# A change to a kernel

A Trainium2 kernel in raw Bass. Each change is traced through the code before it is run; then its result is given, and at the end why.

## The inputs

From the reference program:

~~~python
kernel_name = 'mk_seq_postln_d1_jaxref_r8_047b36'
_drawn_inputs = setup_inputs
def setup_inputs(seed: int=0):
    np.random.seed(seed)
    _w = jnp.asarray
    def _L0_attn_setup():
        import jax, jax.numpy as jnp
        import numpy as np
        B, T, C = (4, 256, 128)
        NH = 16
        HS = C // NH
        key = jax.random.key(seed)
        k1, k2, k3, k4, k5 = jax.random.split(key, 5)
        s_in = 1.0 / np.sqrt(C)
        x = jax.random.normal(k1, (B, T, C), dtype=jnp.float32)
        w_attn = jax.random.normal(k2, (C, 3 * C), dtype=jnp.float32) * s_in
        b_attn = jnp.zeros((3 * C,), dtype=jnp.float32)
        w_proj = jax.random.normal(k3, (C, C), dtype=jnp.float32) * s_in
        b_proj = jnp.zeros((C,), dtype=jnp.float32)
        return {'x': x, 'w_attn': w_attn, 'b_attn': b_attn, 'w_proj': w_proj, 'b_proj': b_proj}
    _L0_attn_in = _L0_attn_setup()
    def _L0_ffn_setup():
        import jax, jax.numpy as jnp
        import numpy as np
        DIM = 128
        def _reference_tuple_inner(x, W_r, W_k, W_v, mu_r, mu_k):
            B, T, C = x.shape
            x_prev = jnp.concatenate([jnp.zeros((B, 1, C), x.dtype), x[:, :-1, :]], axis=1)
            xr = mu_r * x + (1.0 - mu_r) * x_prev
            xk = mu_k * x + (1.0 - mu_k) * x_prev
            r = jax.nn.sigmoid(jnp.einsum('btc,dc->btd', xr, W_r))
            k = jnp.einsum('btc,dc->btd', xk, W_k)
            k_act = jnp.square(jax.nn.relu(k))
            out = r * jnp.einsum('btc,dc->btd', k_act, W_v)
            new_state = x[:, -1, :]
            return (out, new_state)
        key = jax.random.key(seed)
        ks = jax.random.split(key, 6)
        B, T, C = (8, 256, DIM)
        x = jax.random.normal(ks[0], (B, T, C), dtype=jnp.float32)
        s = 1.0 / np.sqrt(C)
        W_r = jax.random.uniform(ks[1], (C, C), jnp.float32, -s, s)
        W_k = jax.random.uniform(ks[2], (C, C), jnp.float32, -s, s)
        W_v = jax.random.uniform(ks[3], (C, C), jnp.float32, -s, s)
        mu_r = jax.random.uniform(ks[4], (C,), jnp.float32)
        mu_k = jax.random.uniform(ks[5], (C,), jnp.float32)
        return {'x': x, 'W_r': W_r, 'W_k': W_k, 'W_v': W_v, 'mu_r': mu_r, 'mu_k': mu_k}
    _L0_ffn_in = _L0_ffn_setup()
    _d = {'L0_attn_x': _L0_attn_in['x'], 'L0_attn_w_attn': _L0_attn_in['w_attn'], 'L0_attn_b_attn': _L0_attn_in['b_attn'], 'L0_attn_w_proj': _L0_attn_in['w_proj'], 'L0_attn_b_proj': _L0_attn_in['b_proj'], 'L0_ffn_W_r': _L0_ffn_in['W_r'], 'L0_ffn_W_k': _L0_ffn_in['W_k'], 'L0_ffn_W_v': _L0_ffn_in['W_v'], 'L0_ffn_mu_r': _L0_ffn_in['mu_r'], 'L0_ffn_mu_k': _L0_ffn_in['mu_k']}
    _x0 = _d['L0_attn_x']
    _d['L0_attn_x'] = jax.random.normal(jax.random.fold_in(jax.random.key(seed), 1), (8, 512, 128), dtype=_x0.dtype)
    del _x0
    return _d
def setup_inputs(seed=0):
    import zlib
    import numpy as np
    out = dict(_drawn_inputs(seed))
    spreads = {'L0_attn_b_attn': (0.0, 0.1), 'L0_attn_b_proj': (0.0, 0.1)}
    factors = {'L0_ffn_W_r': 3.02, 'L0_ffn_mu_r': 6.064}
    for name, (base, spread) in spreads.items():
        noise = np.random.default_rng([zlib.crc32(name.encode()), seed]).standard_normal(out[name].shape)
        drawn = base * np.exp(spread * noise) if base else spread * noise
        out[name] = jnp.asarray(drawn.astype(out[name].dtype))
    for name, factor in factors.items():
        out[name] = (out[name] * factor).astype(out[name].dtype)
    return out
~~~

## The kernel

This version passes the check below. Parts that the changes do not touch are left out, as marked.

~~~python
from contextlib import ExitStack
import concourse.bass as bass
from concourse import mybir
F32 = mybir.dt.float32
BF16 = mybir.dt.bfloat16
U32 = mybir.dt.uint32
ALU = mybir.AluOpType
ACT = mybir.ActivationFunctionType
AX_X = mybir.AxisListType.X
P = 128
NB, T, C = 8, 512, 128
NH = 16
HD = C // NH
NT = T // P
HG = 4
SLOTS = NH // HG
SCALE = float(HD) ** -0.5
EPS = 1e-5
LOWEST = -3.4e38
MASKED = -1e30
Q_PARTS = (0, 0, 0, 1, 1, 2)
K_PARTS = (0, 1, 2, 0, 1, 0)
# ... lines 23 to 29 stand in the diff
MX_PAIR = ([(0, 3)], [(0, 2)], [(1, 3)], [(1, 2)], [(0, 1), (1, 1)], [(0, 0), (1, 0)])
EX_FILLS = [[(2 * p + h, t) for h, t in fill] for p in range(HG // 2) for fill in EX_PAIR]
MX_FILLS = [[(2 * p + h, t) for h, t in fill] for p in range(HG // 2) for fill in MX_PAIR]
# ... lines 33 to 53 stand in the diff
        n[SHARED_BANK[name]] += 1
# ... lines 55 to 61 stand in the diff
                at[b, name] = n[SHARED_BANK[name]]
    for name in TAIL_ORDER:
        n[SHARED_BANK[name]] += 1
        at[NB, name] = n[SHARED_BANK[name]]
    return at
SHARED_USES = shared_uses()
LOOP_FROM, LOOP_TO = 2, 6
def shared_use(name, b):
    if isinstance(b, int):
        return SHARED_USES[b, name]
    first = SHARED_USES[LOOP_FROM, name]
    per = SHARED_USES[LOOP_FROM + 1, name] - first
    return (b - LOOP_FROM) * per + first
def wait(eng, sem, value):
    if not isinstance(value, int) or value > 0:
        eng.wait_ge(sem, value)
# ... lines 78 to 81 left out
def block_kernel(nc, x, w_attn, b_attn, w_proj, b_proj, W_r, W_k, W_v, mu_r, mu_k, out):
    with ExitStack() as ctx:
        def sb(name, shape, dt=F32):
            return ctx.enter_context(nc.sbuf_tensor(name, shape, dt))
        def sem(name):
            return ctx.enter_context(nc.semaphore(name))
# ... lines 88 to 108 left out
        x_in = [sb(f"x_in{i}", [P, NT, C]) for i in range(2)]
        x_res = [sb(f"x_res{i}", [P, NT, C]) for i in range(2)]
        xT = sb("xT", [P, T])
        q_part = sb("q_part", [P, 3, T], BF16)
        k_part = sb("k_part", [P, 3, T], BF16)
        q_rest = sb("q_rest", [P, T])
        k_rest = sb("k_rest", [P, T])
# ... lines 116 to 125 stand in the diff
        mix_cur = [sb(f"mix_cur{i}", [P, T]) for i in range(2)]
        mix_prev = [sb(f"mix_prev{i}", [P, T]) for i in range(2)]
        mixT = [sb(f"mixT{i}", [P, T]) for i in range(2)]
        gate = sb("gate", [P, NT, C])
        relu = sb("relu", [P, T])
        kact = sb("kact", [P, T])
# ... lines 132 to 135 left out
        mv = [sb(f"mv{i}", [P, NT, 2]) for i in range(2)]
        var_eps = [sb(f"var_eps{i}", [P, NT]) for i in range(2)]
        rstd = [sb(f"rstd{i}", [P, NT]) for i in range(2)]
        m_max = [sb(f"m_max{i}", [P, NT, HG]) for i in range(2)]
        masked = [sb(f"masked{i}", [P, T]) for i in range(4)]
        m_part = sb("m_part", [P, NT, 2, HG], BF16)
# ... lines 142 to 148 stand in the diff
        ex_ps = [bank_of(f"ex_ps{i}") for i in range(EX_BANKS)]
        pv_ps = bank_of("pv_ps")
        sh_ps = [bank_of(f"sh_ps{i}") for i in range(2)]
        w_in_loaded, w_loaded = sem("w_in_loaded"), sem("w_loaded")
        b_qk_loaded, vecs_loaded = sem("b_qk_loaded"), sem("vecs_loaded")
        xin_loaded = [sem(f"xin_loaded{i}") for i in range(2)]
        xres_loaded = [sem(f"xres_loaded{i}") for i in range(2)]
        consts_g = sem("consts_g")
        mask_ready = sem("mask_ready")
        consts_v = sem("consts_v")
        ones_stacked = [sem(f"ones_stacked{i}") for i in range(2)]
        q_stacked, k_stacked = sem("q_stacked"), sem("k_stacked")
        rows_stacked = sem("rows_stacked")
        mx_full, mx_read = sem("mx_full"), sem("mx_read")
        ex_full, exp_done = sem("ex_full"), sem("exp_done")
# ... lines 164 to 171 stand in the diff
        mid = [sem("q_mid"), sem("k_mid")]
        low = [sem("q_low"), sem("k_low")]
        xres_ready = sem("xres_ready")
        bn = [sem("bn1"), sem("bn2")]
        mean_var = [sem("mean_var1"), sem("mean_var2")]
        var_ready = [sem("var_ready1"), sem("var_ready2")]
        rstd_ready = [sem("rstd_ready1"), sem("rstd_ready2")]
        x1_done, o_done, h2_done = sem("x1_done"), sem("o_done"), sem("h2_done")
        key_shares, mixed = sem("key_shares"), sem("mixed")
        kact_done = sem("kact_done")
        stored = sem("stored")
        passed_v, passed_g, passed_s = sem("passed_v"), sem("passed_g"), sem("passed_s")
# ... lines 184 to 187 left out
        def fixed(b):
            return isinstance(b, int)
        def has_prev(b):
            return not fixed(b) or b >= 1
        def has_next(b):
            return not fixed(b) or b <= NB - 2
# ... lines 194 to 203 left out
        def wait_full(eng, name, b):
            i = SHARED_BANK[name]
            wait(eng, sh_full[i], shared_use(name, b))
            return sh_ps[i], sh_read[i]
        def wait_read(eng, name, b):
            wait(eng, sh_read[SHARED_BANK[name]], shared_use(name, b))
        block = ctx.enter_context(nc.Block())
        @block.sync
        def _(sp):
            def stack(which, part, b, par):
                if part == 0:
                    wait_apart(sp, exp_done, (b - 1) * (SLOTS * EX_UNITS), passed_s)
                st, part_of, sem_of = ((q_st[par], q_part, q_stacked), (k_st[par], k_part, k_stacked))[which]
                wait(sp, (high, mid, low)[part][which], b + 1)
                for band, band_part in enumerate((Q_PARTS, K_PARTS)[which]):
                    if band_part == part:
                        sp.dma_start(st[band * HD:(band + 1) * HD, :, :], part_of[:, part, :]).then_inc(sem_of, 16)
                if which == 0 and part == 0:
                    sp.dma_start(st[MAX_ROW:MAX_ROW + 2, :, :], zero_b[:, :]).then_inc(q_stacked, 16)
# ... lines 223 to 253 stand in the diff
            sp.dma_start(x_in[0][:, :, :], x_d[0]).then_inc(xin_loaded[0], 16)
            sp.dma_start(w_in[:, :], w_attn).then_inc(w_in_loaded, 16)
            sp.dma_start(b_q[:, :], b_attn[0:C].rearrange("(h d a) -> d h a", d=HD, a=1),
                         allow_slow_non_contiguous=True).then_inc(b_qk_loaded, 16)
            sp.dma_start(b_k[:, :], b_attn[C:2 * C].rearrange("(h d a) -> d h a", d=HD, a=1),
# ... lines 259 to 262 left out
            sp.dma_start(b_v[:, :], b_attn[2 * C:3 * C].rearrange("(p a) -> p a", a=1)).then_inc(vecs_loaded, 16)
# ... lines 264 to 266 left out
            sp.wait_ge(consts_g, 5)
            sp.dma_start(k_st[0][MAX_ROW:MAX_ROW + 2, :, :], neg_one[:, :]).then_inc(ones_stacked[0], 16)
# ... lines 269 to 273 left out
            sp.wait_ge(consts_g, 13)
            sp.dma_start(k_st[1][MAX_ROW:MAX_ROW + 2, :, :], neg_one[:, :]).then_inc(ones_stacked[1], 16)
            sp.wait_ge(consts_v, 7)
            stack_maxima(0, 0, 0, -1, "maxT3")
            def body(b, par):
                for g in range(SLOTS):
                    if g == 0:
# ... lines 281 to 319 stand in the diff
        def _(pe):
            mm = pe.matmul
            def bank(name, b):
                i = SHARED_BANK[name]
                wait(pe, sh_read[i], shared_use(name, b) - 1)
                return sh_ps[i], sh_full[i]
            def transpose4(name, b, src):
                ps, full = bank(name, b)
                for t in range(NT):
                    last = pe.transpose(ps[:, t * P:(t + 1) * P], src(t), ident[:, :])
                last.then_inc(full, 1)
            def product4(name, b, lhs, rhs):
                ps, full = bank(name, b)
                for t in range(NT):
                    last = mm(ps[:, t * P:(t + 1) * P], lhs[:, t * P:(t + 1) * P], rhs, start=True, stop=True)
                last.then_inc(full, 1)
            def product(name, b, lhs, rhs):
                ps, full = bank(name, b)
# ... lines 338 to 346 left out
            def values(step_b):
                product4("v", step_b, xT, w_in[:, 2 * C:3 * C])
            def maxima(b, par, g, u):
# ... lines 350 to 353 left out
                ps, at = mx_ps[u % MX_BANKS], 0
                for h, t in MX_FILLS[u]:
                    n, hd, masked = (t + 1) * P, head_of(g, h), len(MX_FILLS[u]) > 1
                    last = mm(ps[:, at:at + n], q_st[par][:, hd, t * P:(t + 1) * P], k_st[par][:, hd, 0:n],
                              start=True, stop=not masked, skip_group_check=True)
                    at += n
                    if masked:
                        last = mm(ps[:, at - P:at], ident_b[:, :], mask_b[:, :],
                                  start=False, stop=True, skip_group_check=True)
                last.then_inc(mx_full, 1)
            def logits(b, par, g, u):
# ... lines 365 to 367 left out
                ps, at = ex_ps[u % EX_BANKS], 0
                for h, t in EX_FILLS[u]:
                    n, hd = T - t * P, head_of(g, h)
                    last = mm(ps[:, at:at + n], k_st[par][:, hd, t * P:(t + 1) * P], q_st[par][:, hd, t * P:T],
# ... lines 372 to 374 left out
            def max_transposed(name, step_b, b, g):
                wait(pe, m_parts, b * SLOTS + (g + 1))
                ps, full = bank(name, step_b)
                for t in range(NT):
                    last = mm(ps[0:2 * HG, t * P:(t + 1) * P], m_part[:, t, :, :], ident_b[:, :],
                              start=True, stop=True)
                last.then_inc(full, 1)
            def weighted_values(b, par, g, t):
                wait(pe, causal, b * (SLOTS * 2 * NT) + (g * 2 * NT + NT + t + 1))
                if t == 0 and g % 2 == 0:
                    wait(pe, yT_done, b * PAIRS + g // 2)
                if t == 0 and g == 0:
                    wait_read(pe, "v", b - 1)
                for h in range(HG):
                    last = mm(pv_ps[h * VW:(h + 1) * VW, t * P:T], vals[par][:, t, head_of(g, h), :],
                              probs[g % 2][:, h, PCOL[t]:PCOL[t] + T - t * P],
                              start=(t == 0 and g % 2 == 0), stop=(t == NT - 1 and g % 2 == 1),
# ... lines 392 to 399 stand in the diff
                transpose4("x1T", step_b, lambda t: x1[:, t, :])
            def ffn_in(step_b, b):
                wait(pe, mixed, b * 2 + 1)
                product("kT", step_b, w_ffnT[:, 1, :], mixT[1][:, :])
            def ffn_gate(step_b, b):
# ... lines 405 to 409 left out
            pe.wait_ge(consts_g, 2)
# ... lines 411 to 416 left out
            ps, full = bank("wT", -1)
            for w in range(3):
                last = pe.transpose(ps[:, w * P:(w + 1) * P], w_ffn[:, w, :], ident[:, :])
            last.then_inc(full, 1)
            pe.wait_ge(consts_v, 4)
            ps, full = bank("bp", -1)
# ... lines 423 to 432 left out
            def body(b, par):
                for g in range(SLOTS):
                    for step in range(STEPS):
# ... lines 436 to 441 left out
                                maxima(b + 1, 1 - par, g - 2, step)
                        if step in PV_AT and exists(b, g - 1):
                            if g:
                                weighted_values(b, par, g - 1, PV_AT[step])
                            else:
# ... lines 447 to 452 stand in the diff
                            elif (g, step) == (0, 6):
                                queries(b)
                            elif (g, step) == (0, 8):
                                keys(b)
# ... lines 457 to 477 stand in the diff
            ffn_out(NB, last_b)
        @block.scalar
        def _(act):
            def copy(name, b, dst, cols=T):
                ps, read = wait_full(act, name, b)
                act.activation(dst, ps[0:dst.shape[0], 0:cols], ACT.Copy).then_inc(read, 1)
            def exps(b, g, u):
                if u == 0:
                    wait(act, pv_done, b * SLOTS + (g - 1))
                wait(act, ex_full, b * (SLOTS * EX_UNITS) + (g * EX_UNITS + u + 1))
                src = ex_ps[u % EX_BANKS][:, :]
                (h, t), *more = EX_FILLS[u]
                if (h + 1, t) in more:
                    src = src.rearrange("p (h q) -> p h q", h=2)
                    dst = probs[g % 2][:, h:h + 2, PCOL[t]:PCOL[t] + T - t * P]
                else:
                    dst = probs[g % 2][:, h, PCOL[t]:PCOL[t] + T]
                act.activation(dst, src, ACT.Exp, scale=SCALE).then_inc(exp_done, 1)
            def max_rows(name, step_b, n):
                wait(act, rows_stacked, n * 16)
# ... lines 498 to 505 stand in the diff
                name, part, _, bias = q_and_k[i]
                wait(act, (q_stacked, k_stacked)[i], b * (Q_DMAS, K_DMAS)[i])
                ps, _ = wait_full(act, name, step_b)
                act.activation(part[:, 0, :], ps[:, :], ACT.Identity, bias=bias[:, 0:1]).then_inc(high[i], 1)
            def mids(i, step_b, b):
                name, part, rest, _ = q_and_k[i]
                wait_read(act, name, step_b)
                act.activation(part[:, 1, :], rest[:, :], ACT.Copy).then_inc(mid[i], 1)
# ... lines 514 to 523 stand in the diff
                ps, read = wait_full(act, "x1T", step_b)
                m = 1 - i // 2
                if i % 2 == 0:
                    act.activation(mix_cur[m][:, :], ps[:, :], ACT.Copy, scale=mu[m][:, 0:1])
                else:
                    act.activation(mix_prev[m][:, 1:T], ps[:, 0:T - 1], ACT.Copy, scale=mu_rest[m][:, 0:1]
                                   ).then_inc(key_shares if i == 1 else read, 1)
            def rectify(step_b):
                ps, read = wait_full(act, "kT", step_b)
                act.activation(relu[:, :], ps[:, :], ACT.Relu).then_inc(read, 1)
            def gates(step_b):
                ps, read = wait_full(act, "r", step_b)
                act.activation(gate[:, :, :], ps[:, :].rearrange("p (t c) -> p t c", t=NT), ACT.Tanh, scale=0.5
                               ).then_inc(read, 1)
# ... lines 538 to 543 left out
            act.wait_ge(consts_g, 12)
            values(-1, 0, 0)
            copy("wT", -1, w_ffnT[:, :, :].rearrange("p w c -> p (w c)"), 3 * C)
            max_rows("maxT3", -1, 0)
            act.wait_ge(consts_g, 16)
            act.wait_ge(consts_v, 6)
            def body(b, par):
                for g in range(SLOTS):
# ... lines 552 to 563 stand in the diff
                            elif (g, step) in ((0, 7), (0, 9)):
                                highs((step - 7) // 2, b, b + 1)
                            elif (g, step) in ((0, 10), (1, 1)):
                                mids(g, b, b + 1)
# ... lines 568 to 582 stand in the diff
            gates(NB)
        @block.vector
        def _(dve):
            def reduce_maxima(b, g, u):
                filled = b * (SLOTS * MX_UNITS) + (g * MX_UNITS + u + 1)
# ... lines 588 to 596 left out
                src = mx_ps[u % MX_BANKS][:, 0:n * heads].rearrange("p (h k) -> p h k", h=heads)
                dve.tensor_reduce(m_max[g % 2][:, t, h:h + heads], src, AX_X, ALU.max).then_inc(mx_read, 1)
            def max_parts(b, g, before, before_b):
                s, m = b * SLOTS + g, m_max[g % 2]
                wait(dve, mx_read, b * (SLOTS * MX_UNITS) + (g + 1) * MX_UNITS)
# ... lines 602 to 605 left out
                dve.tensor_tensor(m_part[:, :, 1, :], m[:, :, :], m_part[:, :, 0, :], ALU.subtract).then_inc(m_parts, 1)
            def rests(i, step_b, b):
                name, part, rest, bias = (("q", q_part, q_rest, b_q), ("k", k_part, k_rest, b_k))[i]
                wait(dve, high[i], b + 1)
                wait(dve, low[i], b)
# ... lines 611 to 626 stand in the diff
                    dve.bn_stats(stats[i][:, t, :], src[:, t, :]).then_inc(bn[i], 1)
                wait_apart(dve, bn[i], b * NT + NT, passed_v)
                for t in range(NT):
                    dve.bn_aggr(mv[i][:, t, :], stats[i][:, t, :]).then_inc(mean_var[i], 1)
            def normed(i, b, src, dst, done):
                wait(dve, rstd_ready[i], b + 1)
                for t in range(NT):
                    dve.tensor_scalar(dst[:, t, :], src[:, t, :], mv[i][:, t, 0:1], rstd[i][:, t:t + 1],
                                      ALU.subtract, ALU.mult).then_inc(done, 1)
            def attention_added(step_b, b, par):
                wait(dve, xres_ready, b + 1)
                wait(dve, x1_done, b * NT)
                ps, read = wait_full(dve, "proj", step_b)
                dve.tensor_tensor(h1[:, :, :], ps[:, :].rearrange("p (t c) -> p t c", t=NT), x_res[par][:, :, :],
                                  ALU.add).then_inc(read, 1)
# ... lines 642 to 647 left out
            def ffn_added(step_b, b):
                wait(dve, o_done, b * NT)
                ps, read = wait_full(dve, "kv", step_b)
                wait_read(dve, "r", step_b)
                dve.scalar_tensor_tensor(out=gated[:, :, :], in0=gate[:, :, :], scalar=1.0,
                                         in1=ps[:, :].rearrange("p (t c) -> p t c", t=NT),
                                         op0=ALU.add, op1=ALU.mult).then_inc(read, 1)
                wait_read(dve, "kv", step_b)
                dve.scalar_tensor_tensor(out=h2[:, :, :], in0=gated[:, :, :], scalar=0.5, in1=x1[:, :, :],
                                         op0=ALU.mult, op1=ALU.add).then_inc(h2_done, 1)
            def ffn_statistics(b):
                wait(dve, h2_done, b + 1)
                statistics(1, b, h2)
            def ffn_normed(b):
                wait(dve, stored, b * 16)
                normed(1, b, h2, o_sb, o_done)
# ... lines 664 to 675 left out
            dve.memset(q_st[1][:, :, :].bitcast(U32), 0).then_inc(consts_v, 1)
            ps, read = wait_full(dve, "bp", -1)
            dve.tensor_tensor(b_out[:, :], ps[:, 0:C], b_o[:, :], ALU.add).then_inc(read, 1)
            dve.wait_ge(mask_ready, 2)
            for g in range(2):
                for u in range(MX_UNITS):
                    reduce_maxima(0, g, u)
                max_parts(0, g, "maxT3" if g else None, -1)
            def body(b, par):
                for g in range(SLOTS):
                    for step in range(STEPS):
                        if exists(b, g + 2):
                            if g < 2:
# ... lines 689 to 714 stand in the diff
                        else:
# ... lines 716 to 726 stand in the diff
            ffn_added(NB, last_b)
            ffn_statistics(last_b)
            ffn_normed(last_b)
        @block.gpsimd
        def _(pool):
            def zero_behind(b, g, pair):
                wait_apart(pool, exp_done, b * (SLOTS * EX_UNITS) + (g * EX_UNITS + 5 * pair + 5), passed_g)
                for t in range(NT):
                    blocks = probs[g % 2][:, 2 * pair:2 * pair + 2, PCOL[t]:PCOL[t] + P]
                    pool.affine_select(out=blocks, in_=blocks, compare_op=ALU.is_ge, fill=0.0, base=0,
                                       pattern=[[0, 2], [1, P]], channel_multiplier=-1).then_inc(causal, 1)
            def lows(b):
                for i, (part, rest) in enumerate(((q_part, q_rest), (k_part, k_rest))):
                    wait(pool, mid[i], b + 1)
                    pool.tensor_tensor(part[:, 2, :], rest[:, :], part[:, 1, :], ALU.subtract).then_inc(low[i], 1)
            def residual_biased(b, par):
                wait(pool, xres_loaded[par], (b // 2 + 1) * 16 if fixed(b) else (b - par) * 8 + 16)
                pool.tensor_tensor(x_res[par][:, :, :], x_res[par][:, :, :],
                                   b_out[:, :].unsqueeze(1).to_broadcast([P, NT, C]), ALU.add).then_inc(xres_ready, 1)
            def deviations(i, b):
                wait(pool, mean_var[i], b * NT + NT)
                wait_apart(pool, (x1_done, o_done)[i], b * NT, passed_g)
                pool.tensor_scalar(var_eps[i][:, :], mv[i][:, :, 1], EPS, None, ALU.add).then_inc(var_ready[i], 1)
                wait(pool, var_ready[i], b + 1)
                pool.tensor_tensor(rstd[i][:, :], var_eps[i][:, :], exponent[:, :], ALU.pow).then_inc(rstd_ready[i], 1)
            def mix(step_b, b):
                if has_prev(b):
                    wait_full(pool, "r", step_b - 1)
                wait(pool, key_shares, b + 1)
                pool.tensor_tensor(mixT[1][:, :], mix_cur[1][:, :], mix_prev[1][:, :], ALU.add).then_inc(mixed, 1)
# ... lines 757 to 765 stand in the diff
            pool.memset(ident[:, :], 0.0).then_inc(consts_g, 1)
            pool.wait_ge(consts_g, 1)
            pool.affine_select(out=ident[:, :], in_=ident[:, :], compare_op=ALU.not_equal, fill=1.0, base=0,
                               pattern=[[-1, P]], channel_multiplier=1).then_inc(consts_g, 1)
            pool.memset(neg_one[:, :], -1.0).then_inc(consts_g, 1)
            pool.memset(zero_b[:, :], 0.0).then_inc(consts_g, 1)
            pool.memset(k_st[0][:, :, :].bitcast(U32), 0).then_inc(consts_g, 1)
            pool.memset(ident_b[:, :], 0.0).then_inc(consts_g, 1)
            pool.wait_ge(consts_g, 6)
            pool.affine_select(out=ident_b[:, :], in_=ident_b[:, :], compare_op=ALU.not_equal, fill=1.0, base=0,
                               pattern=[[-1, P]], channel_multiplier=1).then_inc(consts_g, 1)
            pool.memset(mask_b[:, :], 0.0).then_inc(consts_g, 1)
            pool.wait_ge(consts_g, 8)
            pool.affine_select(out=mask_b[:, :], in_=mask_b[:, :], compare_op=ALU.is_ge, fill=MASKED, base=0,
                               pattern=[[-1, P]], channel_multiplier=1).then_inc(consts_g, 1)
# ... lines 781 to 784 left out
            pool.memset(vals[0][:, :, :, :], 0.0).then_inc(consts_g, 1)
            pool.wait_ge(consts_g, 10)
            ones_column(0)
            lows(0)
            pool.memset(k_st[1][:, :, :].bitcast(U32), 0).then_inc(consts_g, 1)
            pool.memset(vals[1][:, :, :, :], 0.0).then_inc(consts_g, 1)
            pool.wait_ge(consts_g, 14)
            ones_column(1)
            pool.memset(exponent[:, :], -0.5).then_inc(consts_g, 1)
            for i in range(2):
                pool.memset(mix_prev[i][:, 0:1], 0.0).then_inc(consts_g, 1)
            pool.wait_ge(consts_g, 19)
# ... lines 797 to 819 stand in the diff
            deviations(1, last_b)
_INS = ["L0_attn_x", "L0_attn_w_attn", "L0_attn_b_attn", "L0_attn_w_proj", "L0_attn_b_proj",
        "L0_ffn_W_r", "L0_ffn_W_k", "L0_ffn_W_v", "L0_ffn_mu_r", "L0_ffn_mu_k"]
def kernel(**inputs):
# ... lines 824 to 838 left out
~~~

## The check

Each version is built for the chip and then run in the instruction-level simulator with its race detector on. The run must end, and the outputs must be finite and agree with the reference within bounds. A version can fail by a data race, a semaphore race, a deadlock, NaN or inf, wrong values, a read of memory that it has not written, or a refusal by the build. The simulator fills memory that was never written with NaN and refuses most reads of bytes that still belong to an earlier tile.

## Change 1, to the kernel above

~~~diff
--- before.py
+++ after.py
@@ -23,7 +23,6 @@
 MAX_ROW = len(Q_PARTS) * HD
 PAIRS = SLOTS // 2
 VW = 32
-CHUNK = T // 8
 PCOL = (0, 512, 1024, 896)
 PW = 1280
 EX_PAIR = ([(0, 0)], [(0, 1), (0, 3)], [(1, 0)], [(1, 1), (1, 3)], [(0, 2), (1, 2)])
@@ -33,21 +32,21 @@
 EX_UNITS, MX_UNITS = len(EX_FILLS), len(MX_FILLS)
 STEPS = MX_UNITS
 EX_AT = {p * len(MX_PAIR) + i: p * len(EX_PAIR) + i for p in range(HG // 2) for i in range(len(EX_PAIR))}
-PV_AT = {2: 0, 5: 1, 8: 2, 11: 3}
+PV_AT = {2: 0, 4: 1, 6: 2, 8: 3}
 MX_BANKS = 3
 EX_BANKS = 2
 def head_of(g, h):
-    return (g // 2) * 2 * HG + 2 * h + g % 2
+    return h * SLOTS + g
 SHARED_ORDER = (
-    "maxT0 xT q k "
-    "maxT1 "
-    "maxT2 proj v x1T "
-    "maxT3 kT r kv"
+    "maxT0 xT q k Y1 "
+    "ynT maxT1 proj "
+    "x1T maxT2 v Y0 kT "
+    "r maxT3 kv"
 ).split()
 HEAD_ORDER = "xT q k v wT bp maxT3".split()
-TAIL_ORDER = "proj x1T kT r kv".split()
-SHARED_BANK = dict.fromkeys("maxT0 q maxT1 proj x1T kT kv wT".split(), 0) | \
-    dict.fromkeys("xT k maxT2 v maxT3 r bp".split(), 1)
+TAIL_ORDER = "Y1 ynT proj x1T kT r kv".split()
+SHARED_BANK = dict.fromkeys("maxT0 q Y1 maxT1 x1T Y0 r kv wT".split(), 0) | \
+    dict.fromkeys("xT k ynT proj maxT2 v kT maxT3 bp".split(), 1)
 def shared_uses():
     n, at = [0, 0], {}
     for name in HEAD_ORDER:
@@ -55,7 +54,7 @@
         at[-1, name] = n[SHARED_BANK[name]]
     for b in range(NB):
         for name in SHARED_ORDER:
-            prev_missing = b == 0 and name in ("proj", "x1T", "kT", "r", "kv")
+            prev_missing = b == 0 and name in ("Y1", "ynT", "proj", "x1T", "kT", "r", "kv")
             next_missing = b == NB - 1 and name in ("xT", "q", "k", "v", "maxT3")
             if not (prev_missing or next_missing):
                 n[SHARED_BANK[name]] += 1
@@ -116,10 +115,7 @@
         q_st = [sb(f"q_st{i}", [P, NH, T], BF16) for i in range(2)]
         k_st = [sb(f"k_st{i}", [P, NH, T], BF16) for i in range(2)]
         vals = [sb(f"vals{i}", [P, NT, NH, VW]) for i in range(2)]
-        y_raw = sb("y_raw", [P, T])
-        den = sb("den", [P, CHUNK])
-        rden = sb("rden", [P, CHUNK])
-        rden_wide = sb("rden_wide", [P, T])
+        yn = sb("yn", [P, NT, C])
         ynT = sb("ynT", [P, T])
         h1 = sb("h1", [P, NT, C])
         x1 = sb("x1", [P, NT, C])
@@ -142,7 +138,7 @@
         m_rows = sb("m_rows", [2 * HG, T], BF16)
         probs = [sb(f"probs{i}", [P, HG, PW]) for i in range(2)]
         yT = sb("yT", [P, T])
-        rden_d = nc.dram_tensor("rden_scratch", (2, NH, T), F32, kind="Internal").ap()
+        rden = sb("rden", [P, NT, HG, 2])
         def bank_of(name):
             return ctx.enter_context(nc.psum_tensor(name, [P, T], F32))
         mx_ps = [bank_of(f"mx_ps{i}") for i in range(MX_BANKS)]
@@ -164,8 +160,6 @@
         m_hi, m_parts = sem("m_hi"), sem("m_parts")
         causal = sem("causal")
         pv_done, yT_done, rden_done = sem("pv_done"), sem("yT_done"), sem("rden_done")
-        y_moved, den_moved = sem("y_moved"), sem("den_moved")
-        rden_out, rden_in, ynT_done = sem("rden_out"), sem("rden_in"), sem("ynT_done")
         sh_full = [sem(f"sh_full{i}") for i in range(2)]
         sh_read = [sem(f"sh_read{i}") for i in range(2)]
         high = [sem("q_high"), sem("k_high")]
@@ -223,31 +217,8 @@
             def stack_maxima(b, par, g, step_b, name):
                 wait_read(sp, name, step_b)
                 first = head_of(g, 0)
-                sp.dma_start(q_st[par][MAX_ROW:MAX_ROW + 2, first:first + 2 * HG - 1:2, :],
+                sp.dma_start(q_st[par][MAX_ROW:MAX_ROW + 2, first::SLOTS, :],
                              m_rows[:, :]).then_inc(rows_stacked, 16)
-            def denominators(b, j):
-                wait(sp, yT_done, b * PAIRS + (j + 1))
-                if j == 0:
-                    wait(sp, rden_done, b)
-                for h in range(HG):
-                    row = yT[h * VW + 2 * HD:h * VW + 2 * HD + 2, :].rearrange("s (c t) -> s c t", t=CHUNK)
-                    at = (j * 2 * HG + 2 * h) * 8
-                    sp.dma_start(den[at:at + 16, :], row).then_inc(den_moved, 16)
-            def products(b, j):
-                wait(sp, yT_done, b * PAIRS + (j + 1))
-                if j == 0:
-                    wait(sp, ynT_done, b)
-                for h in range(HG):
-                    at = (j * 2 * HG + 2 * h) * HD
-                    sp.dma_start(y_raw[at:at + 2 * HD, :], yT[h * VW:h * VW + 2 * HD, :]).then_inc(y_moved, 16)
-            def reciprocals_out(b, par):
-                wait(sp, rden_done, b + 1)
-                sp.dma_start(rden_d[par].rearrange("h (c t) -> (h c) t", t=CHUNK), rden[:, :]).then_inc(rden_out, 16)
-            def reciprocals_in(b, par):
-                wait(sp, rden_out, b * 16 + 16)
-                wait(sp, ynT_done, b)
-                sp.dma_start(rden_wide[:, :], rden_d[par].unsqueeze(1).to_broadcast([NH, HD, T])
-                             ).then_inc(rden_in, 16)
             def store(b):
                 wait(sp, o_done, b * NT + NT)
                 sp.dma_start(out_d[b], o_sb[:, :, :]).then_inc(stored, 16)
@@ -281,39 +252,25 @@
                         if not fixed(b) or b >= 2:
                             wait_read(sp, "proj", b - 1)
                         sp.dma_start(x_res[par][:, :, :], x_d[b]).then_inc(xres_loaded[par], 16)
-                    if g == 1 and has_prev(b):
-                        denominators(b - 1, 1)
-                    if g == 3:
-                        denominators(b, 0)
-                        products(b, 0)
-                    if g == 1 and has_next(b):
-                        stack(1, 1, b + 1, 1 - par)
-                        for which in range(2):
-                            stack(which, 2, b + 1, 1 - par)
                     if exists(b, g + 1):
                         if g < SLOTS - 1:
                             stack_maxima(b, par, g + 1, b, f"maxT{g}")
                         else:
                             stack_maxima(b + 1, 1 - par, 0, b, f"maxT{g}")
-                    if g == 1 and has_prev(b):
-                        products(b - 1, 1)
-                        reciprocals_out(b - 1, 1 - par)
-                        reciprocals_in(b - 1, 1 - par)
                     if g == 0 and has_next(b):
-                        stack(0, 0, b + 1, 1 - par)
-                        stack(1, 0, b + 1, 1 - par)
-                        stack(0, 1, b + 1, 1 - par)
+                        for part in range(2):
+                            for which in range(2):
+                                stack(which, part, b + 1, 1 - par)
+                    elif g == 1 and has_next(b):
+                        for which in range(2):
+                            stack(which, 2, b + 1, 1 - par)
                     if g == 2 and (not fixed(b) or b >= 2):
                         store(b - 2)
                     if g == 3 and (not fixed(b) or b + 2 < NB):
                         wait_read(sp, "xT", b - 1)
                         sp.dma_start(x_in[par][:, :, :], x_d[b + 2]).then_inc(xin_loaded[par], 16)
             over_sequences(sp, body)
-            denominators(NB - 1, 1)
-            products(NB - 1, 1)
             store(NB - 2)
-            reciprocals_out(NB - 1, (NB - 1) % 2)
-            reciprocals_in(NB - 1, (NB - 1) % 2)
             store(NB - 1)
             sp.wait_ge(stored, 16 * NB)
         @block.tensor
@@ -392,8 +349,14 @@
                               skip_group_check=True)
                 if t == NT - 1:
                     last.then_inc(pv_done, 1)
-            def project(step_b, b):
-                wait(pe, ynT_done, b + 1)
+            def back_to_rows(name, step_b, b, j):
+                wait(pe, yT_done, b * PAIRS + (j + 1))
+                transpose4(name, step_b, lambda t: yT[:, t * P:(t + 1) * P])
+            def attention_transposed(step_b):
+                wait_read(pe, "Y1", step_b)
+                transpose4("ynT", step_b, lambda t: yn[:, t, :])
+            def project(step_b):
+                wait_read(pe, "ynT", step_b)
                 product4("proj", step_b, ynT, w_o[:, :])
             def x1_transposed(step_b, b):
                 wait(pe, x1_done, b * NT + NT)
@@ -447,6 +410,8 @@
                                 weighted_values(b - 1, 1 - par, SLOTS - 1, PV_AT[step])
                         if step == 3 and exists(b, g + 1):
                             max_transposed(f"maxT{g}", b, b, g + 1)
+                        if (g, step) == (2, 10):
+                            back_to_rows("Y0", b, b, 0)
                         if has_next(b):
                             if (g, step) == (0, 4):
                                 x_transposed(b, b + 1, 1 - par)
@@ -457,21 +422,27 @@
                             elif (g, step) == (2, 7):
                                 values(b)
                         if has_prev(b):
-                            if (g, step) == (2, 0):
-                                project(b, b - 1)
+                            if (g, step) == (0, 10):
+                                back_to_rows("Y1", b, b - 1, 1)
+                            elif (g, step) == (1, 1):
+                                attention_transposed(b)
+                            elif (g, step) == (1, 4):
+                                project(b)
+                            elif (g, step) == (2, 2):
+                                x1_transposed(b, b - 1)
                             elif (g, step) == (2, 11):
-                                x1_transposed(b, b - 1)
-                            elif (g, step) == (3, 6):
                                 ffn_in(b, b - 1)
-                            elif (g, step) == (3, 9):
+                            elif (g, step) == (3, 1):
                                 ffn_gate(b, b - 1)
-                            elif (g, step) == (3, 11):
+                            elif (g, step) == (3, 5):
                                 ffn_out(b, b - 1)
             over_sequences(pe, body)
             last_b = NB - 1
             for t in range(NT):
                 weighted_values(last_b, last_b % 2, SLOTS - 1, t)
-            project(NB, last_b)
+            back_to_rows("Y1", NB, last_b, 1)
+            attention_transposed(NB)
+            project(NB)
             x1_transposed(NB, last_b)
             ffn_in(NB, last_b)
             ffn_gate(NB, last_b)
@@ -498,8 +469,10 @@
                 copy(name, step_b, m_rows[:, :])
             def sums(b, j):
                 wait(act, pv_done, b * SLOTS + (2 * j + 2))
-                wait(act, den_moved, b * (PAIRS * HG * 16) + j * (HG * 16))
-                wait(act, y_moved, b * (PAIRS * HG * 16) + j * (HG * 16))
+                if j == 1:
+                    wait_full(act, "Y0", b)
+                elif has_prev(b):
+                    wait_full(act, "Y1", b)
                 act.activation(yT[:, :], pv_ps[:, :], ACT.Copy).then_inc(yT_done, 1)
             q_and_k = (("q", q_part, q_rest, b_q), ("k", k_part, k_rest, b_k))
             def highs(i, step_b, b):
@@ -514,10 +487,10 @@
             def values(step_b, b, par):
                 wait(act, pv_done, b * SLOTS - SLOTS)
                 ps, read = wait_full(act, "v", step_b)
-                values = vals[par][:, :, :, :].rearrange("p t (i s) w -> p t i s w", s=2)
-                src = ps[:, :].rearrange("p (t i s d) -> p t i s d", t=NT, s=2, d=HD)
+                dst = vals[par][:, :, :, :].rearrange("p t (i s) w -> p (t i) s w", s=2)
+                src = ps[:, :].rearrange("p (i s d) -> p i s d", s=2, d=HD)
                 for s in range(2):
-                    last = act.activation(values[:, :, :, s, s * HD:(s + 1) * HD], src[:, :, :, s, :], ACT.Copy)
+                    last = act.activation(dst[:, :, s, s * HD:(s + 1) * HD], src[:, :, s, :], ACT.Copy)
                 last.then_inc(read, 1)
             def share(i, step_b, b):
                 wait(act, mixed, b * 2)
@@ -552,12 +525,10 @@
                     for step in range(STEPS):
                         if step in EX_AT:
                             exps(b, g, EX_AT[step])
-                        if (g, step) == (3, 0):
-                            sums(b, 0)
-                        if (g, step) == (1, 0) and has_prev(b):
-                            sums(b - 1, 1)
                         if step == 4 and exists(b, g + 1):
                             max_rows(f"maxT{g}", b, b * SLOTS + (g + 1))
+                        if (g, step) == (2, 9):
+                            sums(b, 0)
                         if has_next(b):
                             if (g, step) == (0, 5):
                                 copy("xT", b, xT[:, :])
@@ -568,15 +539,20 @@
                             elif (g, step) == (2, 8):
                                 values(b, b + 1, 1 - par)
                         if has_prev(b):
-                            if g == 3 and 1 <= step <= 5 and step != 4:
-                                share((1, 2, 3, 5).index(step), b, b - 1)
-                            elif (g, step) == (3, 7):
+                            if (g, step) == (0, 9):
+                                sums(b - 1, 1)
+                            elif (g, step) == (1, 2):
+                                copy("ynT", b, ynT[:, :])
+                            elif g == 2 and step in (3, 5, 6, 7):
+                                share((3, 5, 6, 7).index(step), b, b - 1)
+                            elif (g, step) == (3, 0):
                                 rectify(b)
-                            elif (g, step) == (3, 10):
+                            elif (g, step) == (3, 2):
                                 gates(b)
             over_sequences(act, body)
             last_b = NB - 1
             sums(last_b, 1)
+            copy("ynT", NB, ynT[:, :])
             for i in range(4):
                 share(i, NB, last_b)
             rectify(NB)
@@ -611,16 +587,17 @@
                 ps, read = wait_full(dve, name, step_b)
                 dve.scalar_tensor_tensor(out=rest[:, :], in0=ps[:, :], scalar=bias[:, 0:1], in1=part[:, 0, :],
                                          op0=ALU.add, op1=ALU.subtract).then_inc(read, 1)
-            def reciprocals(b):
-                wait(dve, den_moved, b * (PAIRS * HG * 16) + PAIRS * HG * 16)
-                wait(dve, rden_out, b * 16)
-                dve.reciprocal(rden[:, :], den[:, :]).then_inc(rden_done, 1)
-            def normalise(step_b, b):
-                wait(dve, y_moved, b * (PAIRS * HG * 16) + PAIRS * HG * 16)
-                wait(dve, rden_in, b * 16 + 16)
-                if has_prev(b):
-                    wait_full(dve, "proj", step_b - 1)
-                dve.tensor_tensor(ynT[:, :], y_raw[:, :], rden_wide[:, :], ALU.mult).then_inc(ynT_done, 1)
+            def normalise(name, step_b, b, j):
+                ps, read = wait_full(dve, name, step_b)
+                y = ps[:, :].rearrange("p (t h w) -> p (t h) w", t=NT, h=HG)
+                r = rden[:, :, :, :].rearrange("p t h s -> p (t h) s")
+                dve.reciprocal(r, y[:, :, 2 * HD:2 * HD + 2]).then_inc(rden_done, 1)
+                wait(dve, rden_done, b * PAIRS + (j + 1))
+                if j == 0 and has_prev(b):
+                    wait_full(dve, "ynT", step_b)
+                dst = yn[:, :, :].rearrange("p t (h g d) -> p (t h) g d", h=HG, d=HD)[:, :, 2 * j:2 * j + 2, :]
+                dve.tensor_tensor(dst, y[:, :, 0:2 * HD].rearrange("p i (s d) -> p i s d", s=2),
+                                  r.unsqueeze(3).to_broadcast([P, NT * HG, 2, HD]), ALU.mult).then_inc(read, 1)
             def statistics(i, b, src):
                 wait(dve, rstd_ready[i], b)
                 for t in range(NT):
@@ -689,26 +666,25 @@
                                 reduce_maxima(b, g + 2, step)
                             else:
                                 reduce_maxima(b + 1, g - 2, step)
+                        if (g, step) == (2, 11):
+                            normalise("Y0", b, b, 0)
                         if has_next(b) and (g, step) in ((0, 8), (0, 10)):
                             rests((step - 8) // 2, b, b + 1)
-                        if not fixed(b) or b >= 2:
-                            if (g, step) == (0, 0):
-                                ffn_added(b - 1, b - 2)
-                            elif (g, step) == (0, 2):
-                                ffn_statistics(b - 2)
-                            elif (g, step) == (1, 2):
-                                ffn_normed(b - 2)
+                        if (g, step) == (0, 3) and (not fixed(b) or b >= 2):
+                            ffn_normed(b - 2)
                         if has_prev(b):
-                            if (g, step) == (1, 5):
-                                reciprocals(b - 1)
-                            elif (g, step) == (1, 10):
-                                normalise(b, b - 1)
-                            elif (g, step) == (2, 1):
+                            if (g, step) == (0, 11):
+                                normalise("Y1", b, b - 1, 1)
+                            elif (g, step) == (1, 5):
                                 attention_added(b, b - 1, 1 - par)
-                            elif (g, step) == (2, 2):
+                            elif (g, step) == (1, 6):
                                 attention_statistics(b, b - 1)
-                            elif (g, step) == (2, 8):
+                            elif (g, step) == (2, 0):
                                 attention_normed(b, b - 1)
+                            elif (g, step) == (3, 6):
+                                ffn_added(b, b - 1)
+                            elif (g, step) == (3, 8):
+                                ffn_statistics(b - 1)
                     if exists(b, g + 2):
                         if g < 2:
                             max_parts(b, g + 2, f"maxT{g}", b)
@@ -716,11 +692,8 @@
                             max_parts(b + 1, g - 2, f"maxT{g}", b)
             over_sequences(dve, body)
             last_b = NB - 1
-            ffn_added(last_b, last_b - 1)
-            ffn_statistics(last_b - 1)
             ffn_normed(last_b - 1)
-            reciprocals(last_b)
-            normalise(NB, last_b)
+            normalise("Y1", NB, last_b, 1)
             attention_added(NB, last_b, last_b % 2)
             attention_statistics(NB, last_b)
             attention_normed(NB, last_b)
@@ -757,9 +730,9 @@
                 wait_read(pool, "x1T", step_b)
                 pool.tensor_tensor(mixT[0][:, :], mix_cur[0][:, :], mix_prev[0][:, :], ALU.add).then_inc(mixed, 1)
             def ones_column(par):
-                values = vals[par][:, :, :, :].rearrange("p t (i s) w -> p t i s w", s=2)
+                dst = vals[par][:, :, :, :].rearrange("p t (i s) w -> p (t i) s w", s=2)
                 for s in range(2):
-                    pool.memset(values[:, :, :, s, 2 * HD + s:2 * HD + s + 1], 1.0).then_inc(consts_g, 1)
+                    pool.memset(dst[:, :, s, 2 * HD + s:2 * HD + s + 1], 1.0).then_inc(consts_g, 1)
             def squares(step_b):
                 wait_read(pool, "kT", step_b)
                 pool.tensor_tensor(kact[:, :], relu[:, :], relu[:, :], ALU.mult).then_inc(kact_done, 1)
@@ -797,23 +770,22 @@
             wait_read(pool, "bp", -1)
             def body(b, par):
                 for g in range(SLOTS):
-                    if g == 0 and (not fixed(b) or b >= 2):
-                        deviations(1, b - 2)
-                    if g == 1 and has_next(b):
+                    if g == 0:
+                        residual_biased(b, par)
+                    elif g == 1 and has_next(b):
                         lows(b + 1)
-                    if g == 1:
-                        residual_biased(b, par)
-                    if (g, has_prev(b)) == (2, True):
+                    elif (g, has_prev(b)) == (3, True):
+                        squares(b)
+                    zero_behind(b, g, 0)
+                    if (g, has_prev(b)) == (1, True):
                         deviations(0, b - 1)
-                    if (g, has_prev(b)) == (3, True):
+                    elif (g, has_prev(b)) == (2, True):
                         mix(b, b - 1)
-                    zero_behind(b, g, 0)
-                    if (g, has_prev(b)) == (3, True):
-                        squares(b)
+                    elif (g, has_prev(b)) == (3, True):
+                        deviations(1, b - 1)
                     zero_behind(b, g, 1)
             over_sequences(pool, body)
             last_b = NB - 1
-            deviations(1, last_b - 1)
             deviations(0, last_b)
             mix(NB, last_b)
             squares(NB)
~~~

### Trace

1. The diff in order.
   - `CHUNK` goes. `PV_AT` becomes steps 2, 4, 6, 8. `head_of` becomes `h * SLOTS + g`. `SHARED_ORDER` and `SHARED_BANK` gain `Y1`, `ynT`, `Y0`; `TAIL_ORDER` gains `Y1`, `ynT`.
   - `y_raw`, `den`, `rden_wide`, the DRAM scratch and five semaphores go. `yn` and a small `rden` arrive.
   - SP loses its moves, and the stride of `stack_maxima` and the order of the stacks change.
   - PE gains `back_to_rows` and `attention_transposed`. ACT's `sums` gets new waits, and ACT copies `ynT`.
   - DVE's `normalise` reads PSUM. Residual stages move on DVE and Pool, and views of `vals` merge t and i.

2. Does the printed PE order match `SHARED_ORDER`? Slot 0: `maxT0` at step 3, `xT` 4, `q` 6, `k` 8, `Y1` 10. Slot 1: `ynT` 1, `maxT1` 3, `proj` 4. Slot 2: `x1T` 2, `maxT2` 3, `v` 7, `Y0` 10, `kT` 11. Slot 3: `r` 1, `maxT3` 3, `kv` 5. This is the list exactly. Bank 0 takes maxT0, q, Y1, maxT1, x1T, Y0, r, kv (8 uses). Bank 1 takes xT, k, ynT, proj, maxT2, v, kT, maxT3 (8 uses).

3. Do the counts hold at the ends and in the loop? Body 0 skips the seven names that need a predecessor, as `prev_missing` says, and keeps `Y0`. Its bank 0 uses are maxT0, q, maxT1, Y0. Bodies 1 to 6 are full, so `per` is 8 and a symbolic b-1 at b=2 lands on body 1. Body 7 omits xT, q, k, v, maxT3, matching `has_next` and `exists`. The tail on PE is Y1, ynT, proj, x1T, kT, r, kv, the same as `TAIL_ORDER`. Banks of the head names are unchanged.

4. Are heads still placed right? Head 4h+g has parity g%2, so `vals` puts its values at columns (g%2)*8 and its one at 16+g%2. Groups 2j and 2j+1 fill both halves of the first 16 of each 32 rows in `pv_ps`, and its rows 16 and 17. After the transpose, column t*128+32h+w holds row 32h+w. `normalise` takes w 0:16 and 16:18. The destination `(h g d)` with g in 2j:2j+2 is channel 32h+8g+d, which is head 4h+g in natural order. The old code also left `ynT` natural: `(j*2*HG+2h)*HD`. So `w_o` still fits.

5. Maximum rows: `first::SLOTS` with first=g picks g, g+4, g+8, g+12, four heads in h order. The source stays `m_rows[:, :]`, eight rows. Logits and maxima use the same `head_of`. The groups are disjoint, so a write for group g+1 misses the heads read for g+2.

6. Are the new operands legal? `reciprocal` has a PSUM fp32 input [P,16,2] and an SBUF output. The multiply has one PSUM input and one SBUF input. The Trainium skill's page on PSUM allows a VectorE instruction one PSUM tensor input, so this stands. Merges: in `yn`, t stride 128 = 4*32; in `vals`, t stride 512 = 8*64; both join. Each has at most three free dims. Transposes are fp32 128x128 into 512 columns, one bank.

7. Could `normalise` divide by zero or NaN? All 128 rows of `pv_ps` are written, four h at 32 rows. Unused columns of `vals` are zero from the memset. Columns 16 and 17 receive sums of exponentials from the even and odd group. Only those are inverted.

8. Can `yT` be overwritten early? `sums(b,0)` waits for `Y1` full of step b, whose transposes read the preceding content. `sums(b,1)` waits for `Y0` full of b. At b=0, j=0 no earlier reader exists. The writer of `pv_ps` after it waits `yT_done` 2b+g//2. The PV of group 1 ends at (2,8), ACT sums at (2,9), PE transposes at (2,10); likewise (0,8), (0,9), (0,10).

9. `rden` is single. The Trainium skill's page on VectorE warns that DRAIN does not make a same-engine read after write safe. Here `wait(dve, rden_done, b * PAIRS + (j + 1))` sits between: for b=0 it asks 1 then 2, for b=3, 7 then 8, for b=7, 15 then 16, one increment each. Overwriting it for Y1 follows Y1 full, which needed every earlier read of bank 0, Y0's multiply included.

10. `yn`: the transposes wait for `Y1` read, and Y0's read comes earlier in the same bank's count, so both halves have landed. The j=0 rewrite waits for `ynT` full at step b. The j=1 rewrite comes after that wait. `ynT`: the ACT copy follows a full count from PE issued after the prior `proj`, and matmuls complete in order. `project` waits for the copy.

11. Does an engine cycle arise in slots 0 and 1? Y1 needs q read by DVE at (0,8), behind ACT high at (0,7). ynT needs k read at DVE (0,10) and Y1 read at (0,11). ACT copies ynT at (1,2), PE projects at (1,4), DVE adds at (1,5). SP's last stack of slot 0 needs ACT mids at (1,1), whose exponentials need group 1's rows. SP issued those before the stacks. Pool lows in slot 1 then feed SP part 2, needed by PE only at (2,0).

12. Slots 2 and 3: DVE (2,0) needs Pool's deviations after the first mask of slot 1, fed by DVE (1,6). x1T at (2,2) feeds shares on ACT at 3, 5, 6, 7. Y0 needs the last. Pool mix feeds kT (2,11) and r (3,1). r needs Y0 read at DVE (2,11). rectify (3,0) frees bank 1 for maxT3 and feeds squares, which feed kv (3,5). DVE (3,6) and (3,8) feed Pool's deviations, before the second mask needed at the next (0,2). No edge points backward.

13. Moved reuse. `residual_biased` in slot 0 follows SP's load, which waits for `proj` of b-1, the last reader of that parity. `h2` is rewritten after `o_done` (b-1)*4, fed by `ffn_normed(b-2)` at (0,3). `gate` is rewritten after r full, and r shares bank 0 with kv, so the gated product has read it. `kact` and `relu` follow kT full, behind the previous kv on PE. Stores cover 0 to 5 in bodies, then 6 and 7. `mixT` is held by `wait_full(pool, "r", step_b - 1)`.

14. `attention_normed`'s own waits are left out. Even so, `ffn_statistics` waits on `h2_done` before the next rewrite of `x1`. The body of `wait_apart` is also left out; its calls keep their form. Removed semaphores have no surviving printed waiter. SBUF use falls.

15. Weighing: no fault was found. The riskiest new access is the DVE read of `rden` just written, closed by the `rden_done` wait, next to the reuse of `yT`, closed by the `wait_full` calls in `sums`. The remaining doubt lies in the omitted lines. The forecast is a pass.

Verdict before the run: it passes the check (chance of passing: 89 in 100).

### Result

The version passed the check.

## Why change 1 passed

A near version was refused by the build:

~~~text
AssertionError: matmul: the stationary operand (lhsT) lowers to [[512, 128], [256, 2], [1, 64]], which must be a [K, M] pattern with exactly one free dimension (got 3 dims including the partition dim); slice or rearrange lhsT so its free dims merge (the compiler back end: "RHS AP can only have one free dimension")
  line 192, in over_sequences: body(b, b % 2)
  line 428, in body: attention_transposed(b)
  line 357, in attention_transposed: transpose4("ynT", step_b, lambda t: yn[:, :, t, :])
  line 286, in transpose4: last = pe.transpose(ps[:, t * P:(t + 1) * P], src(t), ident[:, :])
~~~

From that version to this one:

~~~diff
--- before.py
+++ after.py
@@ -37,5 +37,5 @@
 EX_BANKS = 2
 def head_of(g, h):
-    return (g // 2) * 2 * HG + 2 * h + g % 2
+    return h * SLOTS + g
 SHARED_ORDER = (
     "maxT0 xT q k Y1 "
@@ -116,5 +116,5 @@
         k_st = [sb(f"k_st{i}", [P, NH, T], BF16) for i in range(2)]
         vals = [sb(f"vals{i}", [P, NT, NH, VW]) for i in range(2)]
-        yn = sb("yn", [P, PAIRS, NT, C // PAIRS])
+        yn = sb("yn", [P, NT, C])
         ynT = sb("ynT", [P, T])
         h1 = sb("h1", [P, NT, C])
@@ -218,5 +218,5 @@
                 wait_read(sp, name, step_b)
                 first = head_of(g, 0)
-                sp.dma_start(q_st[par][MAX_ROW:MAX_ROW + 2, first:first + 2 * HG - 1:2, :],
+                sp.dma_start(q_st[par][MAX_ROW:MAX_ROW + 2, first::SLOTS, :],
                              m_rows[:, :]).then_inc(rows_stacked, 16)
             def store(b):
@@ -355,5 +355,5 @@
             def attention_transposed(step_b):
                 wait_read(pe, "Y1", step_b)
-                transpose4("ynT", step_b, lambda t: yn[:, :, t, :])
+                transpose4("ynT", step_b, lambda t: yn[:, t, :])
             def project(step_b):
                 wait_read(pe, "ynT", step_b)
@@ -596,5 +596,5 @@
                 if j == 0 and has_prev(b):
                     wait_full(dve, "ynT", step_b)
-                dst = yn[:, j, :, :].rearrange("p t (h s d) -> p (t h) s d", s=2, d=HD)
+                dst = yn[:, :, :].rearrange("p t (h g d) -> p (t h) g d", h=HG, d=HD)[:, :, 2 * j:2 * j + 2, :]
                 dve.tensor_tensor(dst, y[:, :, 0:2 * HD].rearrange("p i (s d) -> p i s d", s=2),
                                   r.unsqueeze(3).to_broadcast([P, NT * HG, 2, HD]), ALU.mult).then_inc(read, 1)
~~~

The place that could most easily break is the layout of `yn`, which DVE writes in two halves and PE then reads whole as a transpose's stationary operand. The near version declared `yn` as `[P, PAIRS, NT, C // PAIRS]` and passed `yn[:, :, t, :]`. That is two runs of 64 elements, 256 apart, and the message prints it as `[[512, 128], [256, 2], [1, 64]]`. The deciding rule comes from the message: lhsT must have exactly one free dimension.

Here `yn` is `[P, NT, C]`, and `yn[:, t, :]` is one run of 128 elements, so the operand is legal.

The split between pairs moves to the DVE write, `[:, :, 2 * j:2 * j + 2, :]`. `head_of` returning `h * SLOTS + g` makes that write fit: channel 32h+8g+d has h stride 32, and 4*32 equals the t stride of 128, so `(t h)` merges. With the old numbering h would step 16, and 4*16 = 64 would not merge with 128 (not run). `first::SLOTS` sends the maxima to the same heads. Channels stay in natural head order for `w_o`.

The order of the two halves is kept by `wait_read(pe, "Y1", step_b)` before the transposes and `wait_full(dve, "ynT", step_b)` before the j=0 rewrite.

The trace in hindsight. The forecast was right. Steps 4 and 6 carry the layout: the channel 32h+8g+d and the merge 128 = 4*32 recount correctly. Step 10 closes the order of both halves. Step 6 did not test what the near version failed on: it checked the transposes only as "fp32 128x128 into 512 columns, one bank", without counting the free dimensions of `yn[:, t, :]`. Step 15 therefore ranked `rden` and `yT` as the riskiest and left the lhsT rule unnamed. Step 14 rested on left-out lines for `attention_normed` and `wait_apart`; the pass settles that doubt for the simulator's check, and nothing about the chip.

To carry over. When a change turns a buffer written in parts into a PE stationary operand, write out the slice's strides and check that its free dimensions merge into one, then check that the part-wise write still lands each head on its channel.
